# Event times of the first block's layer norm in the time-ordered schedule of the final phase (layers 2 and 3)

A Trainium2 kernel in Tile, reviewed for correctness before it was run.

## The reference

~~~python
import numpy as np
import jax
import jax.numpy as jnp
def _softmax(x, axis=-1):
    return jax.nn.softmax(x, axis=axis)
def _gelu(x):
    return jax.nn.gelu(x, approximate=True)
def _silu(x):
    return jax.nn.silu(x)
def _sigmoid(x):
    return jax.nn.sigmoid(x)
def _layernorm(x, axis=-1, eps=1e-5):
    m = jnp.mean(x, axis=axis, keepdims=True)
    v = jnp.var(x, axis=axis, keepdims=True)
    return (x - m) / jnp.sqrt(v + eps)
def _scatter_add(tgt, idx, src, axis=0):
    return tgt.at[idx].add(src)
def _segment_sum(src, seg, n):
    return jax.ops.segment_sum(src, seg, n)
kernel_name = 'mk_adj_preln_d4_adj_256_f066d0'
def setup_inputs(seed: int = 0):
    np.random.seed(seed)
    _w = jnp.asarray
    def _rec_inputs():
        import jax
        import jax.numpy as jnp
        _gk = jax.random.key(seed)
        x = -0.000125 + 0.9999 * jax.random.normal(jax.random.fold_in(_gk, 1), (128, 64, 256), jnp.float32)
        _a = jax.random.bernoulli(jax.random.fold_in(_gk, 2), 0.125, (64, 64))
        _a = jnp.logical_or(_a, jnp.swapaxes(_a, -1, -2))
        _a = jnp.logical_or(_a, jnp.eye(64, dtype=bool))
        _af = _a.astype(jnp.float32)
        _af = _af * jax.random.uniform(jax.random.fold_in(_gk, 3), (64, 64), jnp.float32, 0.05, 0.000488281)
        adj = _af
        return x, adj
    x, adj = _rec_inputs()
    def _L0_gnn_setup():
        import jax, jax.numpy as jnp
        import numpy as np
        B, T, D, H = (64, 2048, 256, 256)
        MAX_SKIP = 4
        def _lstm_last(Wih, Whh, bih, bhh, xs):
            N, _, Hd = xs.shape
            bias = bih + bhh
            def step(carry, x_t):
                h, c = carry
                g = x_t @ Wih.T + h @ Whh.T + bias
                i, f, gg, o = jnp.split(g, 4, axis=-1)
                c = jax.nn.sigmoid(f) * c + jax.nn.sigmoid(i) * jnp.tanh(gg)
                h = jax.nn.sigmoid(o) * jnp.tanh(c)
                return ((h, c), None)
            init = (jnp.zeros((N, Hd), xs.dtype), jnp.zeros((N, Hd), xs.dtype))
            (h_last, _), _ = jax.lax.scan(step, init, jnp.swapaxes(xs, 0, 1))
            return h_last
        key = jax.random.key(seed)
        ks = jax.random.split(key, 8)
        s = 0.05
        x = jax.random.normal(ks[0], (B, T, D), jnp.float32)
        adj = jax.random.uniform(ks[1], (T, T), jnp.float32) / T
        Wg0 = jax.random.normal(ks[2], (D, H), jnp.float32) * s
        bg0 = jnp.zeros((H,), jnp.float32)
        Wg1 = jax.random.normal(ks[3], (H, H), jnp.float32) * s
        bg1 = jnp.zeros((H,), jnp.float32)
        Wih = jax.random.normal(ks[4], (MAX_SKIP, 4 * H, H), jnp.float32) * s
        Whh = jax.random.normal(ks[5], (MAX_SKIP, 4 * H, H), jnp.float32) * s
        bih = jax.random.normal(ks[6], (MAX_SKIP, 4 * H), jnp.float32) * s
        bhh = jax.random.normal(ks[7], (MAX_SKIP, 4 * H), jnp.float32) * s
        return dict(x=x, adj=adj, Wg0=Wg0, bg0=bg0, Wg1=Wg1, bg1=bg1, Wih=Wih, Whh=Whh, bih=bih, bhh=bhh)
    _L0_gnn_all = _L0_gnn_setup()
    _L0_gnn_in = {k: v for k, v in _L0_gnn_all.items() if k in ('Wg0', 'bg0', 'Wg1', 'bg1', 'Wih', 'Whh', 'bih', 'bhh', )}
    del _L0_gnn_all
    def _L1_gnn_setup():
        import jax, jax.numpy as jnp
        import numpy as np
        EPS = 1e-05
        def _batchnorm(x, gamma, beta):
            mu = jnp.mean(x, axis=0)
            var = jnp.var(x, axis=0)
            return (x - mu) * jax.lax.rsqrt(var + EPS) * gamma + beta
        key = jax.random.key(seed)
        ks = jax.random.split(key, 4)
        b, n, d, h, o = (32, 2048, 256, 512, 256)
        features = jax.random.normal(ks[0], (b, n, d), dtype=jnp.float32)
        A = jax.random.uniform(ks[1], (n, n), dtype=jnp.float32)
        lim1 = float(np.sqrt(6.0 / (d + h)))
        W1 = jax.random.uniform(ks[2], (h, d), minval=-lim1, maxval=lim1, dtype=jnp.float32)
        b1 = jnp.zeros((h,), jnp.float32)
        lim2 = float(np.sqrt(6.0 / (h + o)))
        W2 = jax.random.uniform(ks[3], (o, h), minval=-lim2, maxval=lim2, dtype=jnp.float32)
        b2 = jnp.zeros((o,), jnp.float32)
        g1 = jnp.ones((h,), jnp.float32)
        be1 = jnp.zeros((h,), jnp.float32)
        g2 = jnp.ones((o,), jnp.float32)
        be2 = jnp.zeros((o,), jnp.float32)
        return {'features': features, 'A': A, 'W1': W1, 'b1': b1, 'g1': g1, 'be1': be1, 'W2': W2, 'b2': b2, 'g2': g2, 'be2': be2}
    _L1_gnn_all = _L1_gnn_setup()
    _L1_gnn_in = {k: v for k, v in _L1_gnn_all.items() if k in ('W1', 'b1', 'g1', 'be1', 'W2', 'b2', 'g2', 'be2', )}
    del _L1_gnn_all
    def _L2_gnn_setup():
        import jax, jax.numpy as jnp
        import numpy as np
        B, J, F_IN, F_OUT = (16384, 17, 256, 256)
        key = jax.random.key(seed)
        k1, k2, k3, k4 = jax.random.split(key, 4)
        gain = 1.414
        bound = gain * np.sqrt(6.0 / (F_IN + F_OUT))
        W = jax.random.uniform(k2, (3, F_IN, F_OUT), dtype=jnp.float32, minval=-bound, maxval=bound)
        stdv = 1.0 / np.sqrt(F_OUT)
        bias = jax.random.uniform(k4, (F_OUT,), dtype=jnp.float32, minval=-stdv, maxval=stdv)
        return {'x': jax.random.normal(k1, (B, J, F_IN), dtype=jnp.float32), 'W': W, 'adj': jax.random.uniform(k3, (J, J), dtype=jnp.float32), 'bias': bias}
    _L2_gnn_all = _L2_gnn_setup()
    _L2_gnn_in = {k: v for k, v in _L2_gnn_all.items() if k in ('W', 'bias', )}
    del _L2_gnn_all
    def _L3_gnn_setup():
        import jax, jax.numpy as jnp
        import numpy as np
        NEG = -1e+30
        key = jax.random.key(seed)
        ks = jax.random.split(key, 4)
        B, T, C = (4, 4096, 256)
        x = jax.random.normal(ks[0], (B, T, C), dtype=jnp.float32)
        adj_mask = jax.random.normal(ks[1], (T, T), dtype=jnp.float32)
        Wqkv = jax.random.normal(ks[2], (C, 3 * C), dtype=jnp.float32) * (1.0 / np.sqrt(C))
        Wo = jax.random.normal(ks[3], (C, C), dtype=jnp.float32) * (1.0 / np.sqrt(C))
        return {'x': x, 'adj_mask': adj_mask, 'Wqkv': Wqkv, 'Wo': Wo}
    _L3_gnn_all = _L3_gnn_setup()
    _L3_gnn_in = {k: v for k, v in _L3_gnn_all.items() if k in ('Wqkv', 'Wo', )}
    del _L3_gnn_all
    return {
        "x": x,
        "adj": adj,
        "L0_gnn_Wg0": _L0_gnn_in["Wg0"],
        "L0_gnn_bg0": _L0_gnn_in["bg0"],
        "L0_gnn_Wg1": _L0_gnn_in["Wg1"],
        "L0_gnn_bg1": _L0_gnn_in["bg1"],
        "L0_gnn_Wih": _L0_gnn_in["Wih"],
        "L0_gnn_Whh": _L0_gnn_in["Whh"],
        "L0_gnn_bih": _L0_gnn_in["bih"],
        "L0_gnn_bhh": _L0_gnn_in["bhh"],
        "L1_gnn_W1": _L1_gnn_in["W1"],
        "L1_gnn_b1": _L1_gnn_in["b1"],
        "L1_gnn_g1": _L1_gnn_in["g1"],
        "L1_gnn_be1": _L1_gnn_in["be1"],
        "L1_gnn_W2": _L1_gnn_in["W2"],
        "L1_gnn_b2": _L1_gnn_in["b2"],
        "L1_gnn_g2": _L1_gnn_in["g2"],
        "L1_gnn_be2": _L1_gnn_in["be2"],
        "L2_gnn_W": _L2_gnn_in["W"],
        "L2_gnn_bias": _L2_gnn_in["bias"],
        "L3_gnn_Wqkv": _L3_gnn_in["Wqkv"],
        "L3_gnn_Wo": _L3_gnn_in["Wo"],
    }
def reference(x, adj, L0_gnn_Wg0, L0_gnn_bg0, L0_gnn_Wg1, L0_gnn_bg1, L0_gnn_Wih, L0_gnn_Whh, L0_gnn_bih, L0_gnn_bhh, L1_gnn_W1, L1_gnn_b1, L1_gnn_g1, L1_gnn_be1, L1_gnn_W2, L1_gnn_b2, L1_gnn_g2, L1_gnn_be2, L2_gnn_W, L2_gnn_bias, L3_gnn_Wqkv, L3_gnn_Wo):
    import jax
    import jax.numpy as jnp
    def _L0_gnn_ref(x, adj, Wg0, bg0, Wg1, bg1, Wih, Whh, bih, bhh):
        import jax, jax.numpy as jnp
        import numpy as np
        B, T, D, H = (64, 2048, 256, 256)
        MAX_SKIP = 4
        def _lstm_last(Wih, Whh, bih, bhh, xs):
            N, _, Hd = xs.shape
            bias = bih + bhh
            def step(carry, x_t):
                h, c = carry
                g = x_t @ Wih.T + h @ Whh.T + bias
                i, f, gg, o = jnp.split(g, 4, axis=-1)
                c = jax.nn.sigmoid(f) * c + jax.nn.sigmoid(i) * jnp.tanh(gg)
                h = jax.nn.sigmoid(o) * jnp.tanh(c)
                return ((h, c), None)
            init = (jnp.zeros((N, Hd), xs.dtype), jnp.zeros((N, Hd), xs.dtype))
            (h_last, _), _ = jax.lax.scan(step, init, jnp.swapaxes(xs, 0, 1))
            return h_last
        h = jax.nn.relu(jnp.einsum('ts,bsh->bth', adj, x @ Wg0 + bg0))
        h = jax.nn.relu(jnp.einsum('ts,bsh->bth', adj, h @ Wg1 + bg1))
        Bv, Tv, Hd = h.shape
        for p in range(1, MAX_SKIP + 1):
            nw = Tv // p
            wins = h[:, :nw * p, :].reshape(Bv * nw, p, Hd)
            last = _lstm_last(Wih[p - 1], Whh[p - 1], bih[p - 1], bhh[p - 1], wins)
            idx = jnp.arange(nw) * p + (p - 1)
            h = h.at[:, idx, :].set(last.reshape(Bv, nw, Hd))
        return h
    def _L1_gnn_ref(features, A, W1, b1, g1, be1, W2, b2, g2, be2):
        import jax, jax.numpy as jnp
        import numpy as np
        EPS = 1e-05
        def _batchnorm(x, gamma, beta):
            mu = jnp.mean(x, axis=0)
            var = jnp.var(x, axis=0)
            return (x - mu) * jax.lax.rsqrt(var + EPS) * gamma + beta
        b, n, d = features.shape
        A_norm = A + jnp.eye(n, dtype=A.dtype)
        deg = jnp.sum(A_norm, axis=0) + jnp.sum(A_norm, axis=1) - jnp.diagonal(A_norm)
        dinv = jax.lax.rsqrt(deg)
        A_hat = A_norm * dinv[:, None] * dinv[None, :]
        agg = jnp.einsum('nm,bmd->bnd', A_hat, features)
        x = agg.reshape(-1, d)
        h = jax.nn.relu(_batchnorm(x @ W1.T + b1, g1, be1))
        out = h @ W2.T + b2
        out = _batchnorm(out, g2, be2)
        return out.reshape(b, n, -1)
    def _L2_gnn_ref(x, W, adj, bias):
        import jax, jax.numpy as jnp
        import numpy as np
        B, J, F_IN, F_OUT = (16384, 17, 256, 256)
        adj_0 = jnp.diag(jnp.diagonal(adj))
        adj_1 = jnp.triu(adj, k=1)
        adj_2 = jnp.tril(adj, k=-1)
        h = jnp.einsum('bjf,kfo->kbjo', x, W)
        out = jnp.einsum('ij,bjo->bio', adj_0, h[0]) + jnp.einsum('ij,bjo->bio', adj_1, h[1]) + jnp.einsum('ij,bjo->bio', adj_2, h[2])
        return out + bias[None, None, :]
    def _L3_gnn_ref(x, adj_mask, Wqkv, Wo):
        import jax, jax.numpy as jnp
        import numpy as np
        NEG = -1e+30
        B, T, C = x.shape
        qkv = x @ Wqkv
        q, k, v = jnp.split(qkv, 3, axis=-1)
        scale = 1.0 / jnp.sqrt(jnp.asarray(C, dtype=x.dtype))
        scores = jnp.einsum('btd,bsd->bts', q, k) * scale + adj_mask
        causal = jnp.tril(jnp.ones((T, T), dtype=bool))
        scores = jnp.where(causal, scores, NEG)
        attn = jax.nn.softmax(scores, axis=-1)
        y = jnp.einsum('bts,bsd->btd', attn, v)
        return y @ Wo
    h = jnp.maximum(_layernorm(x, axis=-1), 0.0)
    x = x + _L0_gnn_ref(h, adj, L0_gnn_Wg0, L0_gnn_bg0, L0_gnn_Wg1, L0_gnn_bg1, L0_gnn_Wih, L0_gnn_Whh, L0_gnn_bih, L0_gnn_bhh)
    h = jnp.maximum(_layernorm(x, axis=-1), 0.0)
    x = x + _L1_gnn_ref(h, adj, L1_gnn_W1, L1_gnn_b1, L1_gnn_g1, L1_gnn_be1, L1_gnn_W2, L1_gnn_b2, L1_gnn_g2, L1_gnn_be2)
    h = jnp.maximum(_layernorm(x, axis=-1), 0.0)
    x = x + _L2_gnn_ref(h, L2_gnn_W, adj, L2_gnn_bias)
    h = jnp.maximum(_layernorm(x, axis=-1), 0.0)
    x = x + _L3_gnn_ref(h, adj, L3_gnn_Wqkv, L3_gnn_Wo)
    return x
~~~

## The kernel before

This version read memory that it had not written, or went out of bounds:

~~~text
RuntimeError: Attempt to read data for sbuf tensor ln_mv_6818 (id: 685) accessed memory that's potentially conflicting with
  - z2_5348 (line 501, id: 549)
~~~

Parts that the change does not touch are left out, as marked.

~~~python
from contextlib import ExitStack
import concourse.bass as bass
import concourse.tile as tile
from concourse import mybir
from concourse.bass import ts
from concourse.masks import make_identity
from concourse._compat import with_exitstack
F32 = mybir.dt.float32
AF = mybir.ActivationFunctionType
ALU = mybir.AluOpType
AX = mybir.AxisListType
P = 128
EPS = 1e-5
NEG = -1e30
@with_exitstack
def kernel_body(ctx: ExitStack, tc: tile.TileContext, a: dict, out: bass.AP):
    nc = tc.nc
    x = a["x"]
    B, T, D = x.shape
    NT = B * T
    KC = D // P
    SUP = 512
    NS = NT // SUP
    Q = SUP // P
    GRP = 2048
    NG = NT // GRP
    GB = GRP // T
    SG = GRP // SUP
    H1 = a["W1T"].shape[1]
    HC = H1 // P
    NL = a["WihT"].shape[0]
    G4 = a["WihT"].shape[2]
    NM = G4 // P
# ... lines 34 to 38 left out
    const = ctx.enter_context(tc.tile_pool(name="const", bufs=1))
    psum = ctx.enter_context(tc.tile_pool(name="psum", bufs=8, space=bass.MemoryType.PSUM))
    lns = ctx.enter_context(tc.tile_pool(name="lns", bufs=3))
    dram = ctx.enter_context(tc.tile_pool(name="dram", bufs=1, space=bass.MemoryType.DRAM))
    hpool = ctx.enter_context(tc.tile_pool(name="hpool", bufs=1))
    lstm = ExitStack()
    lwb = lstm.enter_context(tc.tile_pool(name="lwb", bufs=1))
    def other_end(name, bufs):
        scope = ExitStack()
        return scope, scope.enter_context(tc.tile_pool(name=name, bufs=bufs, side="right"))
# ... lines 49 to 51 left out
    def bank():
        return psum.tile([P, 512], F32, tag="ps", name="ps")
    def load_const(name, src, shape, pool=const, queue=nc.sync):
        t = pool.tile(shape, F32, tag=name, name=name)
# ... lines 56 to 63 left out
    ident = const.tile([P, P], F32, tag="ident", name="ident")
    make_identity(nc, ident)
    ones = first.tile([P, P], F32, tag="ones", name="ones")
    nc.gpsimd.memset(ones, 1.0)
    mhalf = const.tile([P, 8], F32, tag="mhalf", name="mhalf")
    nc.gpsimd.memset(mhalf, -0.5)
    def block_diag(name, src):
        t = first.tile([P, P], F32, tag=name, name=name)
# ... lines 72 to 79 left out
    warm = const.tile([P, 1], F32, tag="warm", name="warm")
# ... lines 81 to 90 left out
    lbias = const.tile([P, NL, NM], F32, tag="lbias", name="lbias")
    rs_col = const.tile([P, 1], F32, tag="rs_col", name="rs_col")
    rsb = first.tile([P, D], F32, tag="rsb", name="rsb")
    rs_row = first.tile([P, P], F32, tag="rs_row", name="rs_row")
    ahT = const.tile([P, P], F32, tag="ahT", name="ahT")
    deg = const.tile([P, 4], F32, tag="deg", name="deg")
    adj3 = const.tile([P, 3, P], F32, tag="adj3", name="adj3")
    smask = const.tile([P, P], F32, tag="smask", name="smask")
    def row_sums():
        nc.vector.reduce_sum(rs_col, adj_bd, axis=AX.X)
        nc.vector.tensor_scalar_mul(rsb, bg0, rs_col)
        ps = bank()
        nc.tensor.matmul(ps[:, :P], ones, adjT_bd, start=True, stop=True)
        nc.vector.tensor_copy(rs_row, ps[:, :P])
    def adjacencies():
        nc.vector.tensor_add(lbias, con["bih"], con["bhh"])
        scr = first.tile([P, P], F32, tag="scr", name="scr")
# ... lines 108 to 116 left out
        dd = first.tile([P, P], F32, tag="dd", name="dd")
# ... lines 118 to 127 left out
    def normalize(dd):
        ps = bank()
        nc.tensor.matmul(ps[:, :P], ones, dd, start=True, stop=True)
        nc.vector.scalar_tensor_tensor(ahT, ahT, deg[:, 3:4], ps[:, :P], op0=ALU.mult, op1=ALU.mult)
    def bcast_q(t):
        return t[:, None, :].to_broadcast([P, Q, t.shape[1]])
    def norm_of(pool, src):
        st = pool.tile([P, Q, 6], F32, tag="ln_st", name="ln_st")
        mv = pool.tile([P, Q, 2], F32, tag="ln_mv", name="ln_mv")
        rn = pool.tile([P, 2, Q], F32, tag="ln_rn", name="ln_rn")
# ... lines 138 to 149 left out
    def layernorm_relu(pool, src, tag="ln_h", bufs=None):
        rn = norm_of(pool, src)
        h = pool.tile([P, Q, D], F32, tag=tag, name=tag, bufs=bufs)
        normalize_relu(h, src, rn)
        return h
    def aggregate(pool, h, mT, tag, bufs=None):
        g = pool.tile([P, KC, SUP], F32, tag=tag, name=tag, bufs=bufs)
        for c in range(KC):
            p_ = bank()
            for q in range(Q):
                nc.tensor.matmul(p_[:, ts(q, P)], h[:, q, ts(c, P)], mT, start=True, stop=True)
            nc.vector.tensor_copy(g[:, c, :], p_)
        return g
# ... lines 163 to 169 left out
    hT = [(hpool if g < NG - 1 else hlast).tile([P, KC, GRP], F32, tag=f"hT{g}", name=f"hT{g}")
# ... lines 171 to 186 left out
    OF = (None, A11, A12, S4, A22, S1, S2, S3)
    def load_lstm(src, tag, pool):
        w = pool.tile([P, 7, 4, P], F32, tag=tag, name=tag)
# ... lines 190 to 200 left out
    GATES = (("i", 0, AF.Sigmoid), ("g", 2, AF.Tanh), ("f", 1, AF.Sigmoid), ("o", 3, AF.Sigmoid))
    with tc.tile_pool(name="pa", bufs=2) as pa, tc.tile_pool(name="pax", bufs=3) as pax:
        def graph_part(s):
            xt = pax.tile([P, Q, D], F32, tag="xt", name="xt")
# ... lines 205 to 223 left out
            h1 = pa.tile([P, Q, D], F32, tag="h1", name="h1")
# ... lines 225 to 236 left out
            for o in range(KC):
# ... lines 238 to 241 left out
                t = pa.tile([P, SUP], F32, tag="h2", name="h2")
# ... lines 243 to 250 left out
    x1d = [dram.tile([P, Q, D], F32, tag=f"x1d{s}", name=f"x1d{s}") for s in range(NS)]
# ... lines 252 to 258 left out
    def first_product(s):
        xt = pb[0].tile([P, Q, D], F32, tag="xt", name="xt")
# ... lines 261 to 263 left out
        hs = pb[0].tile([P, KC * SUP], F32, tag="hs", name="hs")
# ... lines 265 to 290 left out
    lg = lstm.enter_context(tc.tile_pool(name="lg", bufs=1))
    lh1 = lstm.enter_context(tc.tile_pool(name="lh1", bufs=1))
    even_state = ExitStack()
    lh0 = even_state.enter_context(tc.tile_pool(name="lh0", bufs=1))
# ... lines 295 to 313 left out
    def input_sums(st, j):
        b = [[cols(blk, c, st["p"], j) for c in range(KC)] for blk in st["blk"]]
        t = st["tx"] = []
        for k in range(4):
            t.append(wide(lg.tile([P, 512], F32, tag=f"tx{k}", name="tx")[:, : st["N"]]))
            yield nc.vector.tensor_sub(t[k], *((b[1][0], b[0][0]), (b[1][1], t[0]),
                                               (b[1][1], b[1][0]), (b[0][1], t[1 % len(t)]))[k])
    def state(st, n, h_of_o, last, j):
# ... lines 322 to 327 left out
        if n == 0:
            st["h"] = st["pool"].tile([P, 2, KC, 512], F32, tag="h", name="h")
        nc.vector.tensor_mul(st["h"][:, n, :, : st["N"]], o[:, n, :, : st["N"]],
                             tanh_c[:, n, :, : st["N"]])
    def state_sums(st, engine):
        N = st["N"]
        t = st["th"] = st["pool"].tile([P, 3, 512], F32, tag="th", name="th")
# ... lines 335 to 339 left out
    def gate(t0, st, j, l, w, gi, fn):
        N = st["N"]
        blk, r = st["blk"], {}
        wih, whh = w
        def product(bank_, k):
# ... lines 345 to 350 left out
            nc.tensor.matmul(wide(p_[:, :N]), wih[0][:, OF[k], gi, :], x_,
                             start=first_, stop=(j == 0), skip_group_check=True)
            if j:
                h, th = st["h"], st["th"]
                h_ = (h[:, 0, 0, :N], h[:, 0, 1, :N], h[:, 1, 1, :N], th[:, 2, :N], th[:, 0, :N],
                      th[:, 1, :N], h[:, 1, 0, :N])[k - 1]
                nc.tensor.matmul(p_[:, :N], whh[0][:, OF[k], gi, :], h_,
                                 start=False, stop=True, skip_group_check=True)
        def slot(n, hc):
            return r["G"][:, n, hc, :N]
        def new():
            r["G"] = lg.tile([P, 2, KC, 512], F32, tag="gate", name="gate", bufs=5)
# ... lines 363 to 392 left out
    def step(t0, st, j, last, l, w, short_next):
# ... lines 394 to 403 left out
        if j == 0:
            def new_cell():
                st["c"] = st["pool"].tile([P, 2, KC, 512], F32, tag="cell", name="cell")
# ... lines 407 to 463 left out
    def make_room():
        even_state.close()
        odd_weights.close()
        pb.append(front.enter_context(tc.tile_pool(name="pb", bufs=3, side="right",
# ... lines 468 to 479 left out
    def bn_coeffs(pool, co, stats, c0, c1, prm, name):
        n = c1 - c0
        mv = pool.tile([P, n, 2], F32, tag=f"{name}mv{c0}", name=f"{name}mv")
# ... lines 483 to 490 left out
    co1 = const.tile([P, 3, HC], F32, tag="co1", name="co1")
    co2 = const.tile([P, 3, KC], F32, tag="co2", name="co2")
    spare = ctx.enter_context(tc.tile_pool(name="spare", bufs=1, reuse_waits="tile"))
    hbuf = [spare.tile([P, KC, GRP], F32, tag="hS", name="hS"), *hT]
    with tc.tile_pool(name="pz", bufs=1, reuse_waits="tile") as pz:
        w2 = pz.tile([P, 7, 2, P], F32, tag="w2", name="w2")
# ... lines 497 to 500 left out
        zb = [pz.tile([P, HC - KC, SUP], F32, tag=f"z{s}", name=f"z{s}") for s in range(NS)]
        st1 = pz.tile([P, HC, NS, 6], F32, tag="st1", name="st1")
        st2 = pz.tile([P, KC, NS, 6], F32, tag="st2", name="st2")
# ... lines 504 to 509 left out
        late = ctx.enter_context(tc.tile_pool(name="late", bufs=1, side="right", reuse_waits="tile"))
        wl2 = [weight(f"wl2_{k}", a["W"][k], late) for k in range(3)]
        bl2 = row_bcast("bl2", a["bias"], D, late)
        wqk = late.tile([P, KC, D], F32, tag="wqk", name="wqk")
        aqk = late.tile([P, 7, P], F32, tag="aqk", name="aqk")
        wvo = late.tile([P, KC, D], F32, tag="wvo", name="wvo")
# ... lines 516 to 518 left out
        def second_product(i, tp):
# ... lines 520 to 531 left out
            def sums(name, k, engine):
                if name != "T3" and name not in tt:
                    tt[name] = tp.tile([P, 2, SUP], F32, tag=name, name=name)
# ... lines 535 to 543 left out
            def product(name, j, ks=(0, 1)):
# ... lines 545 to 547 left out
                for k in ks:
# ... lines 549 to 551 left out
                    nc.tensor.matmul(banks[name], w2[:, OF[j], k, :], x_, start=(new and k == 0),
                                     stop=(k == 1), skip_group_check=True)
            def evict(to, o, name):
                nc.scalar.activation(to, banks[name], AF.Identity, bias=con["bn2"][:, 0, o : o + 1])
# ... lines 556 to 586 left out
        with tc.tile_pool(name="tp", bufs=2, reuse_waits="tile") as tp:
            for i in range(NS // 2):
                second_product(i, tp)
            for _, _, fn, args in sorted(events, key=lambda e: e[:2]):
                fn(*args)
        bn_coeffs(lns, co2, st2, 0, KC, con["bn2"], "bn2")
        wT = late.tile([P, 3 * KC, D], F32, tag="wT", name="wT")
        for k in range(3):
            p_ = bank().rearrange("p (d c) -> p d c", d=KC)
            for d in range(KC):
                for c in range(KC):
                    nc.tensor.transpose(p_[:, d, ts(c, P)], wqkv[:, c, ts(k * KC + d, P)], ident)
            nc.scalar.copy(wT[:, k * KC : (k + 1) * KC, :], p_)
        def weight_product(left, right, to):
            p_ = bank().rearrange("p (c m) -> p c m", c=KC)
            for c in range(KC):
                for d in range(KC):
                    nc.tensor.matmul(p_[:, c, :], wT[:, left * KC + d, ts(c, P)], right[:, d, :],
                                     start=(d == 0), stop=(d == KC - 1))
            nc.scalar.copy(to, p_)
        weight_product(0, wT[:, KC : 2 * KC, :], wqk)
        for o in range(2):
            for c in range(2):
                nc.gpsimd.tensor_copy(aqk[:, 2 * o + c, :], wqk[:, c, ts(o, P)])
        weight_sums(aqk)
    PERIOD, HALF = 52.5, SUP // 2
    NP = NS // 2
    with tc.tile_pool(name="pc", bufs=2, reuse_waits="tile") as pc, \
            tc.tile_pool(name="pc1", bufs=1, reuse_waits="tile") as pc1:
        events = []
        def rest(s, at, only_pair, t_T, t_G, t_W, t_h, t_QH, t_S, t_soft, t_E, t_O, end):
            first_, v = s == 0, {}
            y = [yslot(s, c) for c in range(KC)]
            def two(p_):
                return p_.rearrange("p (q d) -> p q d", q=2)
            def q2s(k):
                return slice(2 * k, 2 * k + 2)
            def load():
                v["x1"] = pc.tile([P, Q, D], F32, tag="x1", name="x1")
                nc.sync.dma_start(v["x1"], x1d[s])
            def affine(c):
                nc.vector.tensor_scalar(y[c], y[c], co2[:, 0, c : c + 1], co2[:, 1, c : c + 1],
                                        op0=ALU.mult, op1=ALU.add)
            def turn(k):
                if k == 0:
                    v["x2"] = pc.tile([P, Q, D], F32, tag="x2", name="x2")
                v["T"] = two(bank())
                for q in range(2):
                    for c in range(KC):
                        nc.tensor.transpose(v["T"][:, q, ts(c, P)], y[c][:, ts(2 * k + q, P)], ident)
            def turned(k):
                nc.vector.tensor_add(v["x2"][:, q2s(k)], v["x1"][:, q2s(k)], v["T"])
            def norm(src, tag, halves, t_rows, t_relu):
                def new():
                    v["st"] = pc.tile([P, Q, 6], F32, tag="ln_st", name="ln_st", bufs=4)
                    v["mv"] = pc.tile([P, Q, 2], F32, tag="ln_mv", name="ln_mv", bufs=4)
                    v["rn"] = pc.tile([P, 2, Q], F32, tag="ln_rn", name="ln_rn", bufs=4)
                    v[tag] = pc.tile([P, Q, D], F32, tag=tag, name=tag)
                def stats(q):
                    nc.vector.bn_stats(v["st"][:, q, :], v[src][:, q, :])
                    nc.vector.bn_aggr(v["mv"][:, q, :], v["st"][:, q, :])
                def root(qs):
                    rn = v["rn"][:, 0, qs]
                    nc.vector.tensor_scalar_add(rn, v["mv"][:, qs, 1], EPS)
                    nc.gpsimd.tensor_tensor(rn, rn, mhalf[:, : qs.stop - qs.start], ALU.pow)
                def shift(qs):
                    nc.vector.scalar_tensor_tensor(v["rn"][:, 1, qs], v["mv"][:, qs, 0], -1.0,
                                                   v["rn"][:, 0, qs], op0=ALU.mult, op1=ALU.mult)
                def relu(q):
                    nc.scalar.activation(v[tag][:, q, :], v[src][:, q, :], AF.Relu,
                                         bias=v["rn"][:, 1, q : q + 1], scale=v["rn"][:, 0, q : q + 1])
                at(t_rows[0] - 0.01, new)
                for q in range(Q):
                    at(t_rows[q // 2] + 0.6 * (q % 2), stats, q)
                for k, qs in enumerate((q2s(0), q2s(1)) if halves else (slice(0, Q),)):
                    at(t_relu[k] - 1.5, root, qs)
                    at(t_relu[k] - 0.1, shift, qs)
                    for q in range(qs.start, qs.stop):
                        at(t_relu[k] + 0.6 * (q - qs.start), relu, q)
            def biased():
                nc.gpsimd.tensor_add(v["x2"], v["x2"], bcast_q(bl2))
            def graphs3(c, k):
                if "ag" not in v:
                    v["ag"] = pc.tile([P, KC, 3, SUP], F32, tag="ag3", name="ag3")
                half = [bank()[:, : 6 * T].rearrange("p (q k n) -> p q k n", q=2, k=3)
                        for _ in range(2)]
                for q in range(2):
                    for b in range(2):
                        r = slice(b * T, (b + 1) * T)
                        nc.tensor.matmul(half[b][:, q], v["h2"][r, 2 * k + q, ts(c, P)], adj3[r, :, r],
                                         start=True, stop=True)
                for b in range(2):
                    copy = nc.vector.tensor_copy if b else nc.scalar.copy
                    to = v["ag"][:, c, :, 2 * k * P : (2 * k + 2) * P]
                    copy(to.rearrange("p k (q n) -> p q k n", q=2)[:, :, :, b * T : (b + 1) * T], half[b])
            def weigh(k):
                p_ = v["W"] = two(bank())
                for q in range(2):
                    for n in range(3 * KC):
                        c, m = divmod(n, 3)
                        nc.tensor.matmul(p_[:, q, :], v["ag"][:, c, m, ts(2 * k + q, P)],
                                         wl2[m][:, c, :], start=(n == 0), stop=(n == 3 * KC - 1))
            def weighed(k):
                if k == 0:
                    v["x3"] = pc.tile([P, Q, D], F32, tag="x3", name="x3", bufs=4)
                nc.vector.tensor_add(v["x3"][:, q2s(k)], v["x2"][:, q2s(k)], v["W"])
            def h3(c):
                if c == 0:
                    v["h3T"] = pc.tile([P, KC, SUP], F32, tag="h3T", name="h3T")
                p_ = bank()
                for q in range(Q):
                    nc.tensor.transpose(p_[:, ts(q, P)], v["h3"][:, q, ts(c, P)], ident)
                v["h", c] = p_
            def h3_copy(c):
                nc.vector.tensor_copy(v["h3T"][:, c, :], v["h", c])
            def b_(c, n):
                return v["h3T"][:, c, ts(n, HALF)]
            def qsum(k):
                if k == 1:
                    v["t"] = pc1.tile([P, 5, HALF], F32, tag="tq", name="tq")
                t = v["t"]
                nc.vector.tensor_sub(t[:, k], *(None, (b_(0, 1), b_(0, 0)), (b_(1, 1), t[:, 1]),
                                                (b_(1, 1), b_(0, 1)), (b_(1, 0), t[:, 2]))[k])
            def c_(o, n):
                return v["qk"][:, o, ts(n, HALF)]
            def qproduct(name, j):
                new = ("q", name) not in v
                if new:
                    v["q", name] = bank()[:, :HALF]
                if "qk" not in v:
                    v["qk"] = pc1.tile([P, KC, SUP], F32, tag="qk", name="qk")
                x_ = (b_(0, 0), b_(1, 0), b_(1, 1), *(v["t"][:, k] for k in (4, 1, 2, 3)))[j - 1]
                nc.tensor.matmul(v["q", name], aqk[:, OF[j], :], x_, start=new,
                                 stop=(name, j) in (("a", 4), ("b", 3), ("c", 2)), skip_group_check=True)
            def qcopy(o, n, name):
                nc.scalar.copy(c_(o, n), v["q", name])
            def qadd(o, n, name):
                nc.vector.tensor_add(c_(o, n), c_(o, n), v["q", name])
            def qdirect(o):
                if o == 0:
                    v["qk"] = pc1.tile([P, KC, SUP], F32, tag="qk", name="qk")
                p_ = bank()
                for c in range(KC):
                    nc.tensor.matmul(p_, wqk[:, c, ts(o, P)], v["h3T"][:, c, :],
                                     start=(c == 0), stop=(c == KC - 1))
                nc.scalar.copy(v["qk"][:, o, :], p_)
            def hv(q):
                if q == 0:
                    v["hw"] = pc.tile([P, Q, D], F32, tag="hw", name="hw")
                if q % 2 == 0:
                    v["H"] = two(bank())
                for c in range(KC):
                    nc.tensor.matmul(v["H"][:, q % 2, :], v["h3T"][:, c, ts(q, P)], wvo[:, c, :],
                                     start=(c == 0), stop=(c == KC - 1))
            def hv_copy(k):
                nc.scalar.copy(v["hw"][:, q2s(k)], v["H"])
            def scores():
                v["S"] = bank()
                for q in range(Q):
                    for c in range(KC):
                        nc.tensor.matmul(v["S"][:, ts(q, P)], v["qk"][:, c, ts(q, P)],
                                         v["h3T"][:, c, ts(q, P)], start=(c == 0), stop=(c == KC - 1))
            def masked():
                v["sc"] = pc1.tile([P, Q, P], F32, tag="sc", name="sc")
                nc.vector.scalar_tensor_tensor(v["sc"], v["S"].rearrange("p (q n) -> p q n", q=Q),
                                               D ** -0.5, bcast_q(smask), op0=ALU.mult, op1=ALU.add)
            def largest():
                v["mx"] = pc.tile([P, 3, Q], F32, tag="mx", name="mx")
                nc.vector.tensor_reduce(v["mx"][:, 0, :], v["sc"], AX.X, ALU.max, negate=True)
            def exps(q):
                nc.scalar.activation(v["sc"][:, q, :], v["sc"][:, q, :], AF.Exp,
                                     bias=v["mx"][:, 0, q : q + 1], accum_out=v["mx"][:, 1, q : q + 1])
            def turn_e(qs):
                if qs.start == 0:
                    v["eT"] = pc1.tile([P, SUP], F32, tag="eT", name="eT")
                v["E"] = bank()
                for q in range(qs.start, qs.stop):
                    nc.tensor.transpose(v["E"][:, ts(q, P)], v["sc"][:, q, :], ident)
            def turned_e(qs):
                c = slice(qs.start * P, qs.stop * P)
                nc.vector.tensor_copy(v["eT"][:, c], v["E"][:, c])
                nc.vector.reciprocal(v["mx"][:, 2, qs], v["mx"][:, 1, qs])
            def attend(k):
                v["O", k] = two(bank())
                for q in range(2):
                    nc.tensor.matmul(v["O", k][:, q, :], v["eT"][:, ts(2 * k + q, P)],
                                     v["hw"][:, 2 * k + q, :], start=True, stop=True)
            def attended(k):
                for q in range(2 * k, 2 * k + 2):
                    nc.vector.scalar_tensor_tensor(v["x3"][:, q, :], v["O", k][:, q % 2, :],
                                                   v["mx"][:, 2, q : q + 1], v["x3"][:, q, :],
                                                   op0=ALU.mult, op1=ALU.add)
                if end:
                    nc.sync.dma_start(out_r[s, :, q2s(k)], v["x3"][:, q2s(k)])
                elif k:
                    nc.sync.dma_start(out_r[s], v["x3"])
            at(t_T - 8, load)
            for c in range(KC):
                at(t_T - 2 + 0.6 * c, affine, c)
            for k in range(2):
                at(t_T + 0.45 * k, turn, k)
                at(t_T + 0.45 * k + 0.01, turned, k)
            if first_:
                norm("x2", "h2", True, (t_T + 0.455, t_T + 2.6), (t_T + 2.5, t_T + 4.6))
                at(t_T + 7, biased)
            else:
                norm("x2", "h2", False, (t_T + 1.5, t_T + 2.8), (t_T + 6,))
                at(t_T + 9, biased)
            for k in range(4):
                at(t_G + 0.8 * k, graphs3, *((k % 2, k // 2) if first_ else (k // 2, k % 2)))
            for k in range(2):
                at(t_W[k], weigh, k)
                at(t_W[k] + 5.3, weighed, k)
            norm("x3", "h3", False, (t_W[0] + 5.8, t_W[1] + 5.8), (t_W[1] + 8.8,))
            for c in range(KC):
                at(t_h + 0.45 * c, h3, c)
                at(t_h + 0.45 * (c + 1), h3_copy, c)
            if not end:
                for k in range(1, 5):
                    at(t_h + 1.1 + 0.35 * k, qsum, k)
                u = 0.43
                for k, (name, j) in ((0, ("c", 2)), (1, ("a", 1)), (4, ("b", 5)), (5, ("a", 6)),
                                     (8, ("b", 3)), (9, ("a", 7)), (13, ("a", 4))):
                    at(t_QH + k * u, qproduct, name, j)
                for q, k in enumerate((2, 6, 10, 14)):
                    at(t_QH + k * u, hv, q)
                at(t_QH + 2 * u, qcopy, 0, 0, "a")
                at(t_QH + 3 * u, qadd, 0, 0, "c")
                at(t_QH + 5.1 * u, qcopy, 1, 1, "b")
                at(t_QH + 6.1 * u, qcopy, 0, 1, "a")
                at(t_QH + 8 * u, hv_copy, 0)
                at(t_QH + 10.1 * u, qadd, 1, 1, "a")
                at(t_QH + 10.2 * u, qadd, 0, 1, "b")
                at(t_QH + 14.1 * u, qcopy, 1, 0, "a")
                at(t_QH + 16 * u, hv_copy, 1)
            else:
                for o in range(KC):
                    at(t_QH[0] + 1.7 * o, qdirect, o)
                for q in range(Q):
                    at(t_QH[1 + q], hv, q)
                for k in range(2):
                    at(t_QH[2 + 2 * k] + 0.9, hv_copy, k)
            at(t_S, scores)
            at(t_S + 2, masked)
            at(t_soft, largest)
            for q in range(Q):
                at(t_soft + 0.7 + 0.6 * q, exps, q)
            for k, qs in enumerate((q2s(0), q2s(1)) if end else (slice(0, Q),)):
                at(t_E + 0.2 * k, turn_e, qs)
                at(t_E + 0.2 * k + 0.1, turned_e, qs)
            for k in range(2):
                at(t_O + 0.86 * k, attend, k)
                at(t_O + 0.86 * k + 0.9, attended, k)
        for i in range(NP):
            t0, first_, end = PERIOD * i, i == 0, i == NP - 1
            def at(t, fn, *args, t0=t0):
                events.append((t0 + t, len(events), fn, args))
            rest(2 * i, at, i, -8.6 if first_ else -27.8, 0, (7.0, 12.6), 25.6, 32.6, 40.0, 42.7,
                 49.6 if end else 46.5, 51.5 if end else 48.85, False)
            if first_:
                at(-7.6, weight_product, 2, wo, wvo)
            rest(2 * i + 1, at, i, -3.0 if first_ else -20.6, 12.3 if first_ else 3.5, (19.5, 26.5), 39.1,
                 (42.0, 45.4, 48.3, 49.1, 50.3) if end else 42.0, 46.3 if end else 50.6,
                 49.0 if end else 59.5, 53.4 if end else 64.7, 54.4 if end else 70.3, end)
        for _, _, fn, args in sorted(events, key=lambda e: e[:2]):
            fn(*args)
def kernel(x, adj, L0_gnn_Wg0, L0_gnn_bg0, L0_gnn_Wg1, L0_gnn_bg1, L0_gnn_Wih, L0_gnn_Whh,
           L0_gnn_bih, L0_gnn_bhh, L1_gnn_W1, L1_gnn_b1, L1_gnn_g1, L1_gnn_be1, L1_gnn_W2,
           L1_gnn_b2, L1_gnn_g2, L1_gnn_be2, L2_gnn_W, L2_gnn_bias, L3_gnn_Wqkv, L3_gnn_Wo):
    import numpy as np
    import concourse.bacc as bacc
    from concourse.bass_utils import run_bass_kernel_spmd as run
    def cols(v):
        v = np.asarray(v)
        v = v.reshape(*v.shape[:-1], -1, P)
        return np.moveaxis(v, -1, 0)
    laid = {
        "x": x, "adj": adj, "adjT": np.asarray(adj).T,
        "Wg0": L0_gnn_Wg0, "bg0": L0_gnn_bg0, "Wg1": L0_gnn_Wg1, "bg1": cols(L0_gnn_bg1),
        "WihT": np.asarray(L0_gnn_Wih).transpose(0, 2, 1),
        "WhhT": np.asarray(L0_gnn_Whh).transpose(0, 2, 1),
        "bih": cols(L0_gnn_bih), "bhh": cols(L0_gnn_bhh),
        "W1T": np.asarray(L1_gnn_W1).T, "W2T": np.asarray(L1_gnn_W2).T,
        "bn1": cols(np.stack([L1_gnn_b1, L1_gnn_g1, L1_gnn_be1])),
        "bn2": cols(np.stack([L1_gnn_b2, L1_gnn_g2, L1_gnn_be2])),
        "W": L2_gnn_W, "bias": L2_gnn_bias, "Wqkv": L3_gnn_Wqkv, "Wo": L3_gnn_Wo,
    }
    nc = bacc.Bacc("TRN2", target_bir_lowering=False, num_devices=1)
    arrays, aps = {}, {}
    for name, v in laid.items():
        v = np.ascontiguousarray(v)
        arrays[f"in_{name}_dram"] = v
        aps[name] = nc.dram_tensor(f"in_{name}_dram", v.shape, mybir.dt.from_np(v.dtype),
                                   kind="ExternalInput").ap()
    out = nc.dram_tensor("out_dram", x.shape, F32, kind="ExternalOutput").ap()
    with tile.TileContext(nc) as tc:
        kernel_body(tc, aps, out)
    r = run(nc, [arrays], core_ids=[0])
    return r.results[0]["out_dram"]
~~~

## The change

The last phase emits its instructions from a list of timed events sorted by time. For block 0 the layer norm of `x2` is split into two halves, so that rows 0–1 can be normalized before rows 2–3 are ready. The change moves the second pair of row statistics earlier and the first half's ReLU later. Each half's root, shift and ReLU then follow the statistics they use, while the ReLU of the second half stays where it was.

~~~diff
--- before.py
+++ after.py
@@ -786,9 +786,9 @@
             for k in range(2):
                 at(t_T + 0.45 * k, turn, k)
                 at(t_T + 0.45 * k + 0.01, turned, k)
             if first_:
-                norm("x2", "h2", True, (t_T + 0.455, t_T + 2.6), (t_T + 2.5, t_T + 4.6))
+                norm("x2", "h2", True, (t_T + 0.455, t_T + 1.8), (t_T + 3.2, t_T + 4.6))
                 at(t_T + 7, biased)
             else:
                 norm("x2", "h2", False, (t_T + 1.5, t_T + 2.8), (t_T + 6,))
                 at(t_T + 9, biased)
~~~

## The check

The check is the build for the chip, then a run in the instruction-level simulator with its race detector on. The run must end, and the outputs must be finite and agree with the reference within bounds. The ways it can end:

A. it passes
B. a data race: two accesses to the same memory (SBUF, PSUM or DRAM) that nothing orders, a PSUM bank conflict among them
C. a semaphore race: a wait that different increments can meet, or an increment or clear that is not ordered with a wait and can change what the wait sees
D. deadlock or hang: instructions wait on each other for ever, whether the build finds the cycle, the simulator stops, or the run times out
E. NaN or inf turns up in an output or on the way
F. wrong values: finite, but they differ from the reference by more than the check allows
G. a read of memory that was never written or still holds another tile's data, or an access out of bounds
H. the build refuses the kernel: no space, an operand or instruction that the hardware rules do not allow, or a check of the builder such as low-precision accumulation
I. the chip stops the program with an error

## The review, before the run

**Cause of the earlier failure.** `root(qs)` reads `v["mv"][:, qs, 1]`, and `stats(q)` writes `mv` one row at a time. With the old times, `root` for rows 0–1 was emitted at t_T+1.0 and `stats(1)` at t_T+1.055. `root` for rows 2–3 was at t_T+3.1 and `stats(3)` at t_T+3.2. Both roots read an unwritten row of `ln_mv`, which matches the message about `z2`.

**New times for block 0 (t_T = -8.6).**
- `turned(0)` is at +0.01, `new` at +0.445 and `turned(1)` at +0.46.
- Stats are at +0.455, +1.055, +1.8 and +2.4.
- Roots are at +1.7 and +3.1, shifts at +3.1 and +4.5.
- ReLUs are at +3.2, +3.8, +4.6 and +5.2.
- Every root follows both of its stats, and every shift follows its root.
- `root(1)` and `shift(0)` tie at +3.1 up to rounding, but they touch disjoint columns of `rn`, so either order is right.
- `biased` at +7 follows the last ReLU, and `graphs3` starts at 0, after -3.4.

The edited norm is sound.

**Other norms.** The unsplit form has stats to t_T+3.4 and root at t_T+4.5. For `x3`, the stats end at t_W[1]+6.4 and root is at t_W[1]+7.3. `st`, `mv` and `rn` are shared keys in `v`, but the `x2` norm ends before the `x3` norm calls `new`.

**Slots.** The change adds no tile and no bank, and the order of `bank()` calls is unchanged. `ln_*` has four buffers. In the last pair, `sc` (one buffer) is requested for block 15 at 48.3, before block 14's `turn_e` at 49.6. The scheduler must hold that write back. That code is unchanged and it built before.

**Python names rebound between producer and consumer.** The old run stopped in block 0, so nothing later in this phase has been shown to work.
- `v["T"]`: `turned(0)` at +0.01, rebound at +0.45. Safe.
- `v["W"]`: `weighed(0)` at t_W[0]+5.3; the next `weigh` at +5.6 or +7. Safe.
- `v["E"]` in the last block: `turned_e` at +0.1, rebound at +0.2. Safe.
- `v["H"]`, usual path: `hv` at 2u, 6u, 10u, 14u; copies at 8u and 16u. Safe.
- `v["H"]`, `end` path: not safe.

**The `end` path (s = 15, pair 7).** `t_QH` is `(42.0, 45.4, 48.3, 49.1, 50.3)`. `at(t_QH[1 + q], hv, q)` puts `hv` at 45.4, 48.3, 49.1 and 50.3. `at(t_QH[2 + 2 * k] + 0.9, hv_copy, k)` puts the copies at 49.2 and 51.2.

So `hv(2)` at 49.1 is emitted before `hv_copy(0)` at 49.2. `hv(2)` runs `v["H"] = two(bank())`, and `hv_copy` looks up `v["H"]` when it is called. `hv_copy(0)` therefore copies the second bank, all 512 columns. Only columns 0–255 have been written under that tile; `hv(3)` fills columns 256–511 at 50.3.

Those columns still hold an earlier tile's data. The Trainium skill's PSUM page says a starting matmul clears status bits, not data, so `hv(2)` does not make them valid. Tile cannot order a read after a write that the program issues later. The first bank is never copied, so rows 0–1 of `hw` would also be wrong if the read were allowed.

This is the same kind of fault as the one just repaired, now in PSUM. It does not stop the build: the same lines built before. The simulator should refuse the ScalarE copy.

**Remaining paths.** The Winograd-style q sums read `a`, `b` and `c` in a consistent order. In the last block, `exps` end at 51.5, before `turn_e` at 53.4. `eT`, `tq` and `qk` are each released before reuse.

**Least trust:** the `end` branch's `hv` and `hv_copy` times.

Chances: A 5%, B 2%, C 0.5%, D 2%, E 1%, F 7%, G 81%, H 1%, I 0.5%.

Forecast: G.

## The result

The version read memory that it had not written, or went out of bounds.

~~~text
RuntimeError: Attempt to read data for psum tensor ps_9998 (id: 1026) accessed memory that's potentially conflicting with
  - ps_9929 (line 53, id: 1018)
~~~

## The repair

A later version passed the same check. Against the failing version:

~~~diff
--- before.py
+++ after.py
@@ -819,19 +819,19 @@
                 at(t_QH + 10.2 * u, qadd, 0, 1, "b")
                 at(t_QH + 14.1 * u, qcopy, 1, 0, "a")
                 at(t_QH + 16 * u, hv_copy, 1)
             else:
                 for o in range(KC):
                     at(t_QH[0] + 1.7 * o, qdirect, o)
                 for q in range(Q):
                     at(t_QH[1 + q], hv, q)
                 for k in range(2):
-                    at(t_QH[2 + 2 * k] + 0.9, hv_copy, k)
+                    at(t_QH[2 + 2 * k] + 0.75, hv_copy, k)
             at(t_S, scores)
             at(t_S + 2, masked)
             at(t_soft, largest)
             for q in range(Q):
                 at(t_soft + 0.7 + 0.6 * q, exps, q)
             for k, qs in enumerate((q2s(0), q2s(1)) if end else (slice(0, Q),)):
                 at(t_E + 0.2 * k, turn_e, qs)
                 at(t_E + 0.2 * k + 0.1, turned_e, qs)
             for k in range(2):
~~~

## Why

**The fault.** It lies in the `end` branch of `rest`, which only the last block takes (s = 15, pair 7). There `t_QH` is `(42.0, 45.4, 48.3, 49.1, 50.3)`. Two lines place the events:

- `at(t_QH[1 + q], hv, q)` puts `hv` for q = 0 to 3 at 45.4, 48.3, 49.1 and 50.3.
- `at(t_QH[2 + 2 * k] + 0.9, hv_copy, k)` puts the copies at 48.3 + 0.9 = 49.2 and 50.3 + 0.9 = 51.2.

The sorted order is `hv(0)`, `hv(1)`, `hv(2)`, `hv_copy(0)`, `hv(3)`, `hv_copy(1)`. `hv` takes a new bank for even q, by `v["H"] = two(bank())`. `hv_copy` does not keep the bank that its products went to. It looks up `v["H"]` when it runs: `nc.scalar.copy(v["hw"][:, q2s(k)], v["H"])`. When `hv_copy(0)` runs, `hv(2)` has already rebound the name.

**How the message arises.** `hv_copy(0)` reads all 512 columns of the second bank. `hv(2)` has written only `v["H"][:, 0, :]`, columns 0–255. `hv(3)`, which fills columns 256–511, is emitted later, so the read cannot be made to wait for it. Those columns still belong to the bank's previous tile, and the simulator refuses the read: `psum tensor ps_9998` conflicts with `ps_9929 (line 53, id: 1018)`.

Counting `bank()` calls back from that `hv(2)`, the eighth is block 14's `hv(2)` at 32.6 + 10 × 0.43 = 36.9. With `bufs=8`, that would be the earlier owner if slots are handed out in turn. The message does not confirm it.

**Relation to the change under review.** The edited `norm` times have nothing to do with this fault. They put each `root` after the `stats` it needs, and the `ln_mv` message no longer appears. The `hv_copy` line was already in the earlier version. That run stopped before reaching it, so the fault stayed hidden.

**The repair.** Its one changed line replaces `+ 0.9` by `+ 0.75`. `hv_copy(0)` moves to 49.05, after `hv(1)` at 48.3 and before `hv(2)` at 49.1. `v["H"]` then still names the first bank, and both halves of it are written. Tile can order the copy behind both products.

This is a cure and does more than silence the check. Before it, the products of `hv(0)` and `hv(1)` were never copied, and rows 0–1 of `hw` would have taken contents of the second bank. The line also moves `hv_copy(1)` from 51.2 to 51.05. That is not part of the cure, since both times follow `hv(3)` at 50.3 and precede `attend` at 54.4.

The margin is 0.05 schedule units. Storing the bank under a key that includes the pair, as `attend` does with `v["O", k]`, would remove the dependence on the time of `hv(2)`; the copy would still have to be emitted after both `hv` events of its pair (not run).

**Not settled.** The tool text gives no event or block for `ps_9998`. The tie to `hv_copy(0)` rests on the event arithmetic, and on the later version passing with only this line changed.

## On a chip

It would do harm on a chip: rows 0–1 of `hw` in the last block would take `hv(2)`'s product and leftover PSUM bytes, and `attend` would carry them into the output with nothing shown to raise an error. This rests on the code and on the Trainium skill's PSUM page, which says that a starting matmul clears status bits but not data and that the unwritten bytes stay readable. It was not run on a chip.

## The review in hindsight

The review named both the letter and the place. The deciding step was to treat the last phase as unproven ("The old run stopped in block 0, so nothing later in this phase has been shown to work") and then, for names in `v` that are rebound, compare the consumer's time with the next rebinding.

For `v["H"]` it worked out both paths with numbers. The usual path passed. The `end` path gave `hv(2)` at 49.1 before `hv_copy(0)` at 49.2.

It also derived why a read would be refused, beyond wrong values arising: only columns 0–255 are written under the new tile when the copy reads all 512. That separated G from F, and the tool's PSUM message bears it out.

Its clearing of the edited norm also held, since the `ln_mv` message is gone. No real flaw shows.

## What to carry to other kernels

When a kernel emits its instructions from a time-sorted event list, compute the sorted order on every branch, the special first and last blocks included. For each shared name, check that its consumer runs before the next event that rebinds it. When an edit cures an early stop, check everything after that point as if it were new, because the earlier run never reached it. A full-bank copy also needs every part of the bank written earlier in emission order, since Tile cannot make a read wait for a write that is emitted later.
